# A change to a kernel

A Trainium2 kernel in Tile for eight cores. Each change is traced through the code before it is run; then its result is given, and at the end why.

## The inputs

From the reference program:

~~~python
kernel_name = 'mk_adaln_ffn_d2_seqx_r4_0bfec2'
~~~

The reference program's inputs, by name, type and shape, before any split over the cores:

~~~text
x: bfloat16 [64, 64, 1024]
cond_128: bfloat16 [64, 128]
fside_S_0: bfloat16 [64]
L0_cond_weight: bfloat16 [64, 16, 9]
L0_cond_c_weight: bfloat16 [64, 128]
L0_ffn_base_w: bfloat16 [1024, 1024]
L0_ffn_base_b: bfloat16 [1024]
L0_ffn_A: bfloat16 [64, 1024]
L0_ffn_B: bfloat16 [16, 1024, 64]
L0_ffn_router_w: bfloat16 [16, 1024]
L1_cond_W0: bfloat16 [128, 128]
L1_cond_b0: bfloat16 [128]
L1_cond_W1: bfloat16 [128, 128]
L1_cond_b1: bfloat16 [128]
L1_cond_W2: bfloat16 [128, 8]
L1_cond_b2: bfloat16 [8]
L1_cond_weight: bfloat16 [8, 64, 64, 1]
L1_cond_bias_k: bfloat16 [8, 64]
L1_ffn_base_W: bfloat16 [1024, 1024]
L1_ffn_gate_W: bfloat16 [28, 1024]
L1_ffn_lora_A: bfloat16 [28, 8, 1024]
L1_ffn_lora_B: bfloat16 [28, 1024, 8]
~~~

## The kernel

This version passes the check below.

~~~python
from concourse import bass, mybir
from concourse.libnrt import PhysicalAddress, get_dma_mask_from_physical, logical_to_physical_core_id
BF = mybir.dt.bfloat16
F32 = mybir.dt.float32
ALU = mybir.AluOpType
ACT = mybir.ActivationFunctionType
AX = mybir.AxisListType
CORES = ("core_a", "core_b", "hbm")
def input_shard_spec():
    return {
        "x": (CORES, None, None),
        "cond_128": (CORES, None),
        "L0_ffn_base_w": (CORES, None),
        "L0_ffn_A": (CORES, None),
        "L0_ffn_router_w": (CORES, None),
        "L0_ffn_B": (CORES, None, None),
        "L1_ffn_base_W": (CORES, None),
        "L1_ffn_gate_W": (None, CORES),
        "L1_ffn_lora_A": (None, None, CORES),
        "L1_ffn_lora_B": (None, CORES, None),
    }
def kernel(tc, ins, outs):
    nc = tc.nc
    out = outs[0]
    NT = 4
    with (
        nc.allow_low_precision("bf16 activations"),
        nc.allow_non_contiguous_dma("small strided loads"),
        tc.tile_pool(name="const", bufs=1) as cp,
        tc.tile_pool(name="work", bufs=2) as wp,
        tc.tile_pool(name="acc", bufs=4, space=bass.MemoryType.PSUM) as accp,
        tc.tile_pool(name="tp", bufs=2, space=bass.MemoryType.PSUM) as tpp,
        tc.tile_pool(name="sm", bufs=2, space=bass.MemoryType.PSUM) as smp,
    ):
        def acc():
            return accp.tile([128, 512], F32, tag="acc", name="acc")
        def tpb():
            return tpp.tile([128, 1024], BF, tag="tp", name="tpb")
        def sm():
            return smp.tile([128, 512], F32, tag="sm", name="smp")
        def accb():
            return accp.tile([128, 1024], BF, tag="acc", name="accb")
        def ct(shape, dt, name):
            return cp.tile(shape, dt, name=name, tag=name)
        xp = [ct([128, 1032], BF, f"xp{t}") for t in range(NT)]
        cw = ct([64, 144], BF, "cw")
        cwp = ct([64, 23, 16], BF, "cwp")
        nw = cp.tile([128, 1024], BF, name="nw", tag="n2k", bufs=4)
        nar = cp.tile([10, 1024], BF, name="nar", tag="n2k", bufs=4)
        nB = cp.tile([128, 2, 512], BF, name="nB", tag="n2k", bufs=4)
        nW = cp.tile([128, 1024], BF, name="nW", tag="n2k", bufs=4)
        nla = ct([112, 2, 128], BF, "nla")
        ng_ = ct([28, 128], BF, "ng")
        nlb = ct([28, 1024], BF, "nlb")
        nlT = ct([128, 8, 28], BF, "nlT")
        cnat = ct([8, 128], BF, "cnat")
        ccw = ct([64, 128], BF, "ccw")
        fsb = ct([128, 64], BF, "fsb")
        w0 = ct([128, 128], BF, "w0")
        w1 = ct([128, 128], BF, "w1")
        w2 = ct([128, 8], BF, "w2")
        b0 = ct([128, 1], BF, "b0")
        b1 = ct([128, 1], BF, "b1")
        b2 = ct([8, 8], BF, "b2")
        bk = ct([8, 64], BF, "bk")
        wd = ct([128, 4, 64], BF, "wd")
        wd2 = ct([128, 4, 2, 64], BF, "wd2")
        bbb = ct([128, 1024], BF, "bbb")
        T = ct([128, 2, 8, 64], BF, "T")
        ident = ct([128, 128], BF, "ident")
        i64 = ct([128, 64], BF, "i64")
        m16 = ct([128, 16], BF, "m16")
        mg8 = ct([128, 8], BF, "mg8")
        sel = ct([8, 4, 2, 64], BF, "sel")
        Sx = [ct([128, 8, 130], BF, f"Sx{t}") for t in range(NT)]
        BD = ct([128, 4, 128], BF, "BD")
        dum = ct([1, 8], BF, "dum")
        W1 = ct([128, 8, 1104], BF, "W1")
        W2 = ct([128, 8, 1024], BF, "W2")
        W3 = ct([128, 8, 1532], BF, "W3")
        S1 = ct([128, 1104], BF, "S1")
        S2 = ct([128, 1024], BF, "S2")
        S3 = ct([128, 1532], BF, "S3")
        OG = [ct([128, 7, 1024], BF, f"OG{t}") for t in range(NT)]
        ots = [ct([128, 1024], BF, f"ot{t}") for t in range(NT)]
        st = {}
        E = mybir.EngineType
        with tc.collective(
            replica_groups=[list(range(8))],
            shared_outs=[W1[:], W2[:], W3[:], *[o[:] for o in OG]],
            sems=12,
        ) as cc, tc.manual_schedule(engines={E.PE, E.DVE, E.Activation, E.Pool, E.SP}):
            xf = ins["x"].rearrange("n c l -> (n c) l")
            la = ins["L1_ffn_lora_A"].rearrange("e r d -> (e r) d")
            def ldx(t):
                nc.sync.dma_start(out=xp[t][:, 4:1028], in_=xf[t * 128:(t + 1) * 128, :])
            nc.sync.dma_start(out=cw[:], in_=ins["L0_cond_weight"].rearrange("o c k -> o (c k)"))
            nc.scalar.dma_start(out=nw[:], in_=ins["L0_ffn_base_w"][:, :])
            ldx(0)
            nc.scalar.dma_start(out=nar[0:8, :], in_=ins["L0_ffn_A"][:, :])
            nc.scalar.dma_start(out=nar[8:10, :], in_=ins["L0_ffn_router_w"][:, :])
            ldx(1)
            nc.gpsimd.memset(ident[:], 0.0)
            nc.gpsimd.affine_select(
                out=ident[:], in_=ident[:], compare_op=ALU.not_equal, fill=1.0, base=0,
                pattern=[[-1, 128]], channel_multiplier=1)
            nc.gpsimd.dma_start(out=cnat[:], in_=ins["cond_128"][:, :])
            nc.gpsimd.dma_start(out=ccw[:], in_=ins["L0_cond_c_weight"][:, :])
            nc.gpsimd.dma_start(out=fsb[:], in_=ins["fside_S_0"][:].partition_broadcast(128))
            nc.sync.dma_start(out=w0[:], in_=ins["L1_cond_W0"][:, :])
            nc.sync.dma_start(out=b0[:], in_=ins["L1_cond_b0"][:].unsqueeze(1))
            nc.sync.dma_start(out=w1[:], in_=ins["L1_cond_W1"][:, :])
            nc.sync.dma_start(out=b1[:], in_=ins["L1_cond_b1"][:].unsqueeze(1))
            ldx(2)
            nc.sync.dma_start(
                out=nB[:], in_=ins["L0_ffn_B"].rearrange("e (p i) r -> p e (i r)", i=8))
            ldx(3)
            nc.sync.dma_start(out=w2[:], in_=ins["L1_cond_W2"][:, :])
            nc.sync.dma_start(out=b2[:], in_=ins["L1_cond_b2"][:].partition_broadcast(8))
            nc.sync.dma_start(out=bk[:], in_=ins["L1_cond_bias_k"][:, :])
            nc.sync.dma_start(
                out=wd[:], in_=ins["L1_cond_weight"].rearrange("(h k) o i u -> (k o) h (i u)", k=2))
            nc.sync.dma_start(out=nW[:], in_=ins["L1_ffn_base_W"][:, :])
            nc.sync.dma_start(out=nla[:], in_=la.rearrange("(q p) d -> p q d", q=2))
            nc.sync.dma_start(out=ng_[:], in_=ins["L1_ffn_gate_W"][:, :])
            nc.sync.dma_start(out=nlb[:], in_=ins["L1_ffn_lora_B"].rearrange("e o r -> e (o r)"))
            nc.sync.dma_start(out=bbb[:], in_=ins["L0_ffn_base_b"][:].partition_broadcast(128))
            nc.vector.memset(dum[:], 0.0)
            nc.vector.memset(cwp[:], 0.0)
            for t in range(NT):
                nc.vector.memset(xp[t][:, 0:4], 0.0)
                nc.vector.memset(xp[t][:, 1028:1032], 0.0)
            nc.vector.memset(BD[:], 0.0)
            nc.scalar.activation(out=dum[:], in_=dum[:], func=ACT.Gelu)
            nc.gpsimd.memset(sel[:], 1.0)
            nc.gpsimd.affine_select(
                out=sel[:], in_=sel[:], compare_op=ALU.is_equal, fill=0.0, base=0,
                pattern=[[-2, 4], [-1, 2], [0, 64]], channel_multiplier=1)
            nc.gpsimd.memset(S3[96:128, 1276:1532], 0.0)
            nc.vector.tensor_copy(out=cwp[:, 7:16, :], in_=cw[:].rearrange("o (c k) -> o k c", k=9))
            nc.vector.tensor_tensor(out=i64[:], in0=ident[:, 0:64], in1=ident[:, 64:128], op=ALU.add)
            nc.vector.reduce_sum(out=m16[:], in_=ident[:].rearrange("p (g c) -> p c g", c=16), axis=AX.X)
            nc.vector.reduce_sum(out=mg8[:], in_=ident[:].rearrange("p (g c) -> p g c", c=16), axis=AX.X)
            pT = tpb()
            for u in range(16):
                nc.tensor.transpose(
                    pT[:, u * 64:(u + 1) * 64], cwp[:, u:u + 8, :].rearrange("o u c -> o (u c)"), ident[0:64, 0:64])
            nc.vector.tensor_copy(out=T[:].rearrange("p b u o -> p (b u o)"), in_=pT[:])
            p1 = accb()
            nwv = nw[:].rearrange("o (j p) -> o p j", p=8)
            narv = nar[:].rearrange("o (j p) -> o p j", p=8)
            for p in range(8):
                nc.tensor.transpose(p1[:, p * 128:(p + 1) * 128], nwv[:, 7 - p, :], ident[:])
            p1b = tpb()
            for p in range(8):
                nc.tensor.transpose(p1b[:, p * 10:(p + 1) * 10], narv[:, 7 - p, :], ident[0:10, 0:10])
            S1v = S1[:].rearrange("j (p f) -> j p f", p=8)
            p1v = p1[:].rearrange("j (p f) -> j p f", p=8)
            nc.scalar.copy(out=S1v[:, 0:4, 0:128], in_=p1v[:, 0:4])
            nc.vector.tensor_copy(out=S1v[:, 4:8, 0:128], in_=p1v[:, 4:8])
            nc.vector.tensor_copy(out=S1v[:, :, 128:138], in_=p1b[:, 0:80].rearrange("j (p f) -> j p f", p=8))
            for h in range(2):
                lo, hi = h * 552, (h + 1) * 552
                inc = cc.remote_dma_broadcast_einops(
                    W1[:, :, lo:hi], S1[:, lo:hi], remote_sem=cc.sems[h], repeat="R p f -> S p R f")
                cc.wait_inc(cc.sems[h], inc, acquire=[W1[:, :, lo:hi]])
            def shard2():
                p2 = accb()
                for i in range(8):
                    nc.tensor.transpose(p2[:, i * 128:(i + 1) * 128], nB2[:, i, :], ident[:])
                S2v = S2[:].rearrange("k (o i) -> k i o", i=8)
                p2v = p2[:].rearrange("k (i o) -> k i o", i=8)
                nc.scalar.copy(out=S2v[:, 0:4], in_=p2v[:, 0:4])
                nc.vector.tensor_copy(out=S2v[:, 4:8], in_=p2v[:, 4:8])
                inc = cc.remote_dma_broadcast_einops(W2[:], S2[:], remote_sem=cc.sems[2], repeat="R p f -> S p R f")
                cc.wait_inc(cc.sems[2], inc, acquire=[W2[:]])
            def shard3():
                p3 = accb()
                for c in range(8):
                    nc.tensor.transpose(p3[:, c * 128:(c + 1) * 128], nW[:, c * 128:(c + 1) * 128], ident[:])
                p3b = tpb()
                nlv = nlb[:].rearrange("e (o r) -> e r o", r=8)
                for r in range(8):
                    nc.tensor.transpose(p3b[:, 512 + r * 28:512 + (r + 1) * 28], nlv[:, r, :], ident[0:28, 0:28])
                for q in range(2):
                    nc.tensor.transpose(p3b[:, q * 112:(q + 1) * 112], nla[:, q, :], ident[0:112, 0:112])
                nc.tensor.transpose(p3b[:, 224:252], ng_[:], ident[0:28, 0:28])
                nc.vector.tensor_copy(out=nlT[:], in_=p3b[:, 512:736].rearrange("o (r e) -> o r e", r=8))
                nc.scalar.copy(out=S3[:, 0:512], in_=p3[:, 0:512])
                nc.vector.tensor_copy(out=S3[:, 512:1024], in_=p3[:, 512:1024])
                nc.scalar.copy(out=S3[:, 1024:1276], in_=p3b[:, 0:252])
            def shard3b():
                p3c = tpb()
                for q in range(2):
                    nc.tensor.transpose(
                        p3c[0:112, q * 128:(q + 1) * 128],
                        nlT[:, 4 * q:4 * q + 4, :].rearrange("o r e -> o (r e)"), ident[:])
                nc.vector.tensor_copy(out=S3[0:112, 1276:1532], in_=p3c[0:112, 0:256])
                inc = cc.remote_dma_broadcast_einops(W3[:], S3[:], remote_sem=cc.sems[3], repeat="R p f -> S p R f")
                cc.wait_inc(cc.sems[3], inc, acquire=[W3[:]])
            cT = ct([128, 72], BF, "cT")
            ctxb = ct([128, 8, 64], F32, "ctxb")
            def ctx():
                pc = tpb()
                nc.tensor.transpose(pc[:, 0:8], cnat[:], ident[0:8, 0:8])
                nc.tensor.transpose(pc[:, 8:72], ccw[:], ident[0:64, 0:64])
                nc.vector.tensor_copy(out=cT[:], in_=pc[:, 0:72])
                cTb = cp.tile([128, 8, 128], BF, name="cTb", tag="bb")
                nc.vector.tensor_copy(out=cTb[:], in_=cT[:, 0:8].unsqueeze(2).broadcast_to([128, 8, 128]))
                st["cTb"] = cTb
            def ctx2():
                px, cTb = acc(), st["cTb"]
                for n in range(8):
                    nc.tensor.matmul(px[:, n * 64:(n + 1) * 64], lhsT=cTb[:, n, :], rhs=cT[:, 8:72], start=True, stop=True)
                nc.vector.tensor_tensor(
                    out=ctxb[:], in0=px[:].rearrange("p (n o) -> p n o", n=8),
                    in1=fsb[:].unsqueeze(1).broadcast_to([128, 8, 64]), op=ALU.add)
            def mlp(i):
                w, b = ((w0, b0), (w1, b1))[i]
                h = cT[:, 0:8] if i == 0 else st["h"]
                ph = sm()
                nc.tensor.matmul(ph[:, 0:8], lhsT=w[:], rhs=h, start=True, stop=True)
                hT_ = ct([128, 8], BF, f"hmlp{i}")
                nc.scalar.activation(out=hT_[:], in_=ph[:, 0:8], func=ACT.Gelu, bias=b[:])
                st["h"] = hT_[:]
            def att_l():
                pa = sm()
                nc.tensor.matmul(pa[0:8, 0:8], lhsT=st["h"], rhs=w2[:], start=True, stop=True)
                al = ct([8, 8], F32, "al")
                nc.vector.tensor_tensor(out=al[:], in0=pa[0:8, 0:8], in1=b2[:], op=ALU.add)
                am = ct([8, 1], F32, "am")
                nc.vector.reduce_max(out=am[:], in_=al[:], axis=AX.X)
                nc.vector.tensor_scalar_mul(out=am[:], in0=am[:], scalar1=-1.0)
                ae = ct([8, 8], F32, "ae")
                asum = ct([8, 1], F32, "asum")
                nc.scalar.activation(out=ae[:], in_=al[:], func=ACT.Exp, bias=am[:], accum_out=asum[:])
                st["ae"] = ae, asum
            def att_s():
                ae, asum = st["ae"]
                nc.vector.reciprocal(out=asum[:], in_=asum[:])
                att = ct([8, 8], BF, "att")
                nc.vector.tensor_scalar_mul(out=att[:], in0=ae[:], scalar1=asum[:])
                st["att"] = att
            aggb = ct([128, 8, 64], F32, "aggb")
            attT = ct([8, 8], BF, "attT")
            D = ct([128, 4, 8, 64], BF, "D")
            def att_t():
                pt = tpb()
                nc.tensor.transpose(pt[0:8, 0:8], st["att"][:], ident[0:8, 0:8])
                nc.vector.tensor_copy(out=attT[:], in_=pt[0:8, 0:8])
                attTb = cp.tile([8, 8, 128], BF, name="attTb", tag="bb")
                nc.vector.tensor_copy(out=attTb[:], in_=attT[:].unsqueeze(2).broadcast_to([8, 8, 128]))
                st["attTb"] = attTb
            def att_b():
                ps = sm()
                for c in range(4):
                    nc.tensor.matmul(ps[:, c * 8:(c + 1) * 8], lhsT=sel[:, c, :, :].rearrange("k h o -> k (h o)"),
                                     rhs=attT[:], start=True, stop=True)
                pb = acc()
                for n in range(8):
                    nc.tensor.matmul(pb[:, n * 64:(n + 1) * 64], lhsT=st["attTb"][:, n, :], rhs=bk[:], start=True, stop=True)
                attb = ct([128, 4, 8], BF, "attb")
                nc.vector.tensor_copy(out=attb[:], in_=ps[:, 0:32].rearrange("p (c n) -> p c n", c=4))
                nc.scalar.copy(out=aggb[:], in_=pb[:].rearrange("p (n o) -> p n o", n=8))
                st["attb"] = attb
            def mix_d(c):
                nc.gpsimd.tensor_tensor(
                    out=D[:, c, :, :], in0=i64[:].unsqueeze(1).broadcast_to([128, 8, 64]),
                    in1=st["attb"][:, c, :].unsqueeze(2).broadcast_to([128, 8, 64]), op=ALU.mult)
            def mix_w():
                pg = acc()
                for c in range(4):
                    nc.tensor.matmul(pg[:], lhsT=wd2[:, c, :, :].rearrange("p d i -> p (d i)"),
                                     rhs=D[:, c, :, :].rearrange("p n o -> p (n o)"), start=(c == 0), stop=(c == 3))
                pgv = pg[:].rearrange("p (t n o) -> p t n o", t=4, n=2)
                nc.vector.tensor_copy(out=BD[0:64, :, 0:64], in_=pgv[0:64, :, 0, :])
                nc.scalar.copy(out=BD[64:128, :, 64:128], in_=pgv[64:128, :, 1, :])
            xb = [xp[t][:, 4:1028] for t in range(NT)]
            def bias_x(t):
                nc.gpsimd.tensor_tensor(out=xb[t], in0=xb[t], in1=bbb[:], op=ALU.add)
            hT = [ct([128, 8, 128], BF, f"hT{t}") for t in range(NT)]
            def conv_a(t):
                pq = accb()
                for q in range(8):
                    nc.tensor.transpose(pq[:, q * 128:(q + 1) * 128], xp[t][:, q:q + 1024:8], ident[:])
                xT = wp.tile([128, 8, 8, 16], BF, tag="xT", name="xT")
                pv = pq[:].rearrange("j (q n c) -> j q n c", q=8, n=8)
                xv = xT[:].rearrange("j n q c -> j q n c")
                ed = wp.tile([128, 8, 16], BF, tag="ed", name="ed")
                nc.vector.tensor_tensor(
                    out=ed[:], in0=xp[t][:, 1024:1032].unsqueeze(2).broadcast_to([128, 8, 16]),
                    in1=m16[:].unsqueeze(1).broadcast_to([128, 8, 16]), op=ALU.mult)
                nc.scalar.copy(out=xv[:, :, 0:4], in_=pv[:, :, 0:4])
                nc.vector.tensor_copy(out=xv[:, :, 4:8], in_=pv[:, :, 4:8])
                st["xT", t] = xT
                st["ed", t] = ed
            def conv_b(t):
                xT = st["xT", t]
                pq2 = tpb()
                for n in range(8):
                    nc.tensor.transpose(
                        pq2[:, n * 128:(n + 1) * 128], xT[:, n, :, :].rearrange("j q c -> j (q c)"), ident[:])
                pe = sm()
                nc.tensor.matmul(pe[:, 0:8], lhsT=st["ed", t][:].rearrange("p q c -> p (q c)"), rhs=mg8[:],
                                 start=True, stop=True)
                pv2 = pq2[:].rearrange("p (n j) -> p n j", n=8)
                nc.scalar.copy(out=Sx[t][:, 4:8, 0:128], in_=pv2[:, 4:8, :])
                nc.vector.tensor_copy(out=Sx[t][:, 0:4, 0:128], in_=pv2[:, 0:4, :])
                nc.vector.tensor_copy(out=Sx[t][:, :, 128:129], in_=pe[:, 0:8].unsqueeze(2))
            def conv_mm(t):
                for n in range(2):
                    po = acc()
                    for g in range(4):
                        for b in range(2):
                            nc.tensor.matmul(
                                po[:, g * 128:(g + 1) * 128].rearrange("j (p o) -> j p o", p=8),
                                lhsT=Sx[t][:, 4 * n + g, b:b + 128],
                                rhs=T[:, b, :, 16 * g:16 * g + 16], start=(b == 0), stop=(b == 1))
                    nc.vector.tensor_tensor(
                        out=hT[t][:, :, n * 64:(n + 1) * 64].rearrange("j p (g o) -> j g p o", g=4),
                        in0=po[:].rearrange("j (g p o) -> j g p o", g=4, p=8),
                        in1=ctxb[:, 2 * t + n, :].rearrange("j (g o) -> j g o", g=4).unsqueeze(2)
                        .broadcast_to([128, 4, 8, 16]),
                        op=ALU.add)
            conv_a(0)
            conv_a(1)
            ctx()
            conv_b(0)
            ctx2()
            mlp(0)
            conv_b(1)
            conv_mm(0)
            conv_a(2)
            mlp(1)
            nB2 = cp.tile([128, 8, 128], BF, name="nB2", tag="n2k", bufs=4)
            nc.gpsimd.tensor_copy(out=nB2[:].rearrange("p i (e r) -> p i e r", e=2),
                                  in_=nB[:].rearrange("p e (i r) -> p i e r", i=8))
            nc.gpsimd.tensor_copy(out=wd2[:], in_=wd[:].unsqueeze(2).broadcast_to([128, 4, 2, 64]))
            conv_mm(1)
            att_l()
            conv_b(2)
            shard2()
            conv_a(3)
            att_s()
            conv_mm(2)
            att_t()
            conv_b(3)
            att_b()
            conv_mm(3)
            bias_x(0)
            mix_d(0)
            mix_d(1)
            W1v = W1[:].rearrange("j r (p f) -> j r p f", p=8)
            x1 = [cp.tile([128, 1024], BF, name=f"x1{t}", tag="n2k", bufs=4) for t in range(NT)]
            yT = [ct([128, 8, 128], BF, f"yT{t}") for t in range(3)]
            def topk_gate(lg, n, eps, scale):
                m8 = wp.tile([128, 8], F32, tag="m8", name="m8")
                nc.vector.max(out=m8[:], in_=lg)
                nm = wp.tile([128, 1], F32, tag="nm", name="nm")
                nc.vector.tensor_scalar_mul(out=nm[:], in0=m8[:, 0:1], scalar1=-1.0)
                E = wp.tile([128, n], F32, tag=f"E{n}", name="E")
                Z = wp.tile([128, 1], F32, tag="Z", name="Z")
                Ev = E[:].rearrange("p (a b) -> p a b", b=lg.shape[2]) if len(lg.shape) == 3 else E[:]
                nc.scalar.activation(out=Ev, in_=lg, func=ACT.Exp, bias=nm[:], accum_out=Z[:])
                Em = wp.tile([128, n], F32, tag=f"Em{n}", name="Em")
                s = wp.tile([128, 1], F32, tag="s", name="s")
                Emv = Em[:].rearrange("p (a b) -> p a b", b=lg.shape[2]) if len(lg.shape) == 3 else Em[:]
                nc.vector.scalar_tensor_tensor(
                    out=Emv, in0=lg, scalar=m8[:, 1:2], in1=Ev, op0=ALU.is_ge, op1=ALU.mult, accum_out=s[:])
                if eps:
                    nc.vector.scalar_tensor_tensor(
                        out=s[:], in0=Z[:], scalar=eps, in1=s[:], op0=ALU.mult, op1=ALU.add)
                r = wp.tile([128, 1], F32, tag="r", name="r")
                nc.vector.reciprocal(out=r[:], in_=s[:])
                nc.vector.tensor_scalar_mul(out=r[:], in0=r[:], scalar1=scale)
                return Em, r
            def logits0(t):
                ps0 = sm()
                pv = ps0[:, 0:80].rearrange("p (r f) -> p r f", r=8)
                for p in range(8):
                    nc.tensor.matmul(pv, lhsT=hT[t][:, p, :], rhs=W1v[:, :, p, 128:138],
                                     start=(p == 0), stop=(p == 7))
                Em, r = topk_gate(pv[:, :, 8:10], 16, 1e-6, 0.5)
                hs = wp.tile([128, 64], BF, tag="hs", name="hs")
                nc.vector.tensor_scalar_mul(
                    out=hs[:].rearrange("p (a b) -> p a b", a=8), in0=pv[:, :, 0:8], scalar1=r[:])
                P = wp.tile([128, 16, 64], BF, tag="P", name="P")
                nc.vector.tensor_tensor(
                    out=P[:], in0=hs[:].unsqueeze(1).broadcast_to([128, 16, 64]),
                    in1=Em[:].unsqueeze(2).broadcast_to([128, 16, 64]), op=ALU.mult)
                st["P", t] = P
            def base0(t, h, ps):
                if (t, h) not in st:
                    st[t, h] = acc()
                av = st[t, h][:].rearrange("p (r f) -> p r f", r=4)
                for p in ps:
                    nc.tensor.matmul(av, lhsT=hT[t][:, p, :], rhs=W1v[:, 4 * h:4 * h + 4, p, 0:128],
                                     start=(p == 0), stop=False)
            def tr_p(t):
                P = st["P", t]
                pp = tpb()
                for c in range(8):
                    nc.tensor.transpose(pp[:, c * 128:(c + 1) * 128],
                                        P[:, 2 * c:2 * c + 2, :].rearrange("p e r -> p (e r)"), ident[:])
                PT = wp.tile([128, 8, 128], BF, tag="PT", name="PT")
                ppv = pp[:].rearrange("p (c m) -> p c m", c=8)
                nc.scalar.copy(out=PT[:, 4:8, :], in_=ppv[:, 4:8, :])
                nc.vector.tensor_copy(out=PT[:, 0:4, :], in_=ppv[:, 0:4, :])
                st["PT", t] = PT
            def delta0(t, h):
                PT, a = st["PT", t], st[t, h]
                for c in range(8):
                    nc.tensor.matmul(a[:], lhsT=PT[:, c, :], rhs=W2[:, c, h * 512:(h + 1) * 512],
                                     start=False, stop=(c == 7))
                nc.vector.tensor_tensor(out=x1[t][:, h * 512:(h + 1) * 512], in0=a[:],
                                        in1=xb[t][:, h * 512:(h + 1) * 512], op=ALU.add)
            def cond1(t):
                y = yT[t % 3]
                for h in range(2):
                    py = acc()
                    for c in range(4):
                        d = 4 * h + c
                        nc.tensor.matmul(py[:, c * 128:(c + 1) * 128], lhsT=x1[t][:, d * 128:(d + 1) * 128],
                                         rhs=BD[:, t, :], start=True, stop=True)
                    nc.vector.tensor_tensor(
                        out=y[:, 4 * h:4 * h + 4, :], in0=py[:].rearrange("p (c m) -> p c m", c=4),
                        in1=aggb[:, 2 * t:2 * t + 2, :].rearrange("p n o -> p (n o)").unsqueeze(1)
                        .broadcast_to([128, 4, 128]), op=ALU.add)
            def logits1(t):
                y = yT[t % 3]
                ps1 = sm()
                for c in range(8):
                    nc.tensor.matmul(ps1[:, 0:252], lhsT=y[:, c, :], rhs=W3[:, c, 1024:1276],
                                     start=(c == 0), stop=(c == 7))
                Em, r = topk_gate(ps1[:, 224:252], 28, 0.0, 2.0)
                G = wp.tile([128, 28], F32, tag="G", name="G")
                nc.vector.tensor_scalar_mul(out=G[:], in0=Em[:], scalar1=r[:])
                H = wp.tile([128, 8, 28], BF, tag="H", name="H")
                nc.vector.tensor_tensor(
                    out=H[:], in0=ps1[:, 0:224].rearrange("p (e r) -> p r e", e=28),
                    in1=G[:].unsqueeze(1).broadcast_to([128, 8, 28]), op=ALU.mult)
                st["H", t] = H
            def base1(t, i, w):
                n = w // 128
                a = acc()
                st["o", t, i] = a
                y = yT[t % 3]
                av = a[:, 0:w].rearrange("p (r f) -> p r f", r=n)
                for c in range(8):
                    nc.tensor.matmul(av, lhsT=y[:, c, :], rhs=W3[:, n * i:n * i + n, c * 128:(c + 1) * 128],
                                     start=(c == 0), stop=False)
            def tr_h(t):
                H = st["H", t]
                pp = tpb()
                for q in range(2):
                    nc.tensor.transpose(pp[0:112, q * 128:(q + 1) * 128],
                                        H[:, 4 * q:4 * q + 4, :].rearrange("p r e -> p (r e)"), ident[:])
                HT = wp.tile([112, 2, 128], BF, tag="HT", name="HT")
                nc.scalar.copy(out=HT[:], in_=pp[0:112, 0:256].rearrange("p (q m) -> p q m", q=2))
                st["HT", t] = HT
            def lora1(t, i, w):
                n = w // 128
                a, HT = st["o", t, i], st["HT", t]
                av = a[:, 0:w].rearrange("p (r f) -> p r f", r=n)
                for q in range(2):
                    nc.tensor.matmul(
                        av, lhsT=HT[:, q, :], rhs=W3[0:112, n * i:n * i + n, 1276 + q * 128:1276 + (q + 1) * 128],
                        start=False, stop=(q == 1))
                nc.vector.tensor_tensor(out=ots[t][:, w * i:w * i + w], in0=a[:, 0:w],
                                        in1=x1[t][:, w * i:w * i + w], op=ALU.add)
            def out1(t, i, w):
                base1(t, i, w)
                lora1(t, i, w)
            base0(0, 0, range(4))
            base0(0, 1, range(4))
            logits0(0)
            base0(0, 0, range(4, 8))
            base0(0, 1, range(4, 8))
            shard3()
            logits0(1)
            base0(1, 0, range(8))
            shard3b()
            tr_p(0)
            base0(1, 1, range(8))
            for t in (1, 2, 3):
                bias_x(t)
                if t < 3:
                    mix_d(t + 1)
            delta0(0, 0)
            tr_p(1)
            delta0(0, 1)
            logits0(2)
            delta0(1, 0)
            mix_w()
            delta0(1, 1)
            cond1(0)
            base0(2, 0, range(8))
            cond1(1)
            base0(2, 1, range(4))
            tr_p(2)
            base0(2, 1, range(4, 8))
            logits1(0)
            delta0(2, 0)
            delta0(2, 1)
            logits0(3)
            logits1(1)
            base1(0, 0, 512)
            tr_h(0)
            cond1(2)
            lora1(0, 0, 512)
            out1(0, 1, 512)
            base0(3, 0, range(8))
            logits1(2)
            base0(3, 1, range(4))
            tr_p(3)
            tr_h(1)
            base0(3, 1, range(4, 8))
            out1(1, 0, 512)
            out1(1, 1, 512)
            tr_h(2)
            out1(2, 0, 512)
            delta0(3, 0)
            delta0(3, 1)
            cond1(3)
            logits1(3)
            out1(2, 1, 512)
            base1(3, 0, 256)
            base1(3, 1, 256)
            tr_h(3)
            lora1(3, 0, 256)
            lora1(3, 1, 256)
            out1(3, 2, 256)
            out1(3, 3, 256)
            pieces = [(0, 0, 1024), (1, 0, 1024), (2, 0, 512), (2, 512, 512)]
            pieces += [(3, 256 * i, 256) for i in range(4)]
            pieces = [(t, lo, w, cc.sems[4 + k]) for k, (t, lo, w) in enumerate(pieces)]
            ov = out.rearrange("(r t n) c l -> r t (n c) l", r=8, t=NT)
            ovr = out.rearrange("(r t n) c l -> t (n c) r l", r=8, t=NT)
            def phys(arm, rank):
                return logical_to_physical_core_id(arm.logical - arm.logical % 8 + rank, arm.node_id_4)
            for arm in tc.SwitchCoreId([mybir.EngineType.Pool, mybir.EngineType.SP], n=256):
                rank = arm.logical % 8
                root = phys(arm, 0)
                if rank:
                    pa = PhysicalAddress.from_phys(root, node_id=arm.node_id_4)
                    for t, lo, w, sem in pieces:
                        cc.remote_dma(
                            OG[t][:, rank - 1, lo:lo + w], ots[t][:, lo:lo + w], remote_sem=sem,
                            pid=pa.pnc, routing_id=pa.rid,
                            dma_engine_mask=get_dma_mask_from_physical(arm.pa.phys, root))
                else:
                    inc = sum(bin(get_dma_mask_from_physical(phys(arm, r), root)).count("1") for r in range(1, 8))
                    for t, lo, w, sem in pieces:
                        nc.sync.dma_start(out=ov[0, t][:, lo:lo + w], in_=ots[t][:, lo:lo + w])
                        cc.wait_inc(sem, inc, acquire=[OG[t][:, :, lo:lo + w]])
                        nc.sync.dma_start(out=ovr[t][:, 1:8, lo:lo + w], in_=OG[t][:, :, lo:lo + w])
~~~

## The check

Each version is built for the chip and then run in the instruction-level simulator with its race detector on. The run must end, and the outputs must be finite and agree with the reference within bounds. A version can fail by a data race, a semaphore race, a deadlock, NaN or inf, wrong values, a read of memory that it has not written, or a refusal by the build. The simulator fills memory that was never written with NaN and refuses most reads of bytes that still belong to an earlier tile. Tile gives a tile its slot at its first write; tiles of one tag take their slots in the order in which the code first writes them, while other ready work may be reordered; a deadlock over slots is found when the kernel is built.

## Change 1, to the kernel above

~~~diff
--- before.py
+++ after.py
@@ -92,14 +92,14 @@
         ) as cc, tc.manual_schedule(engines={E.PE, E.DVE, E.Activation, E.Pool, E.SP}):
             xf = ins["x"].rearrange("n c l -> (n c) l")
             la = ins["L1_ffn_lora_A"].rearrange("e r d -> (e r) d")
-            def ldx(t):
-                nc.sync.dma_start(out=xp[t][:, 4:1028], in_=xf[t * 128:(t + 1) * 128, :])
-            nc.sync.dma_start(out=cw[:], in_=ins["L0_cond_weight"].rearrange("o c k -> o (c k)"))
-            nc.scalar.dma_start(out=nw[:], in_=ins["L0_ffn_base_w"][:, :])
-            ldx(0)
+            def ldx(eng, t):
+                eng.dma_start(out=xp[t][:, 4:1028], in_=xf[t * 128:(t + 1) * 128, :])
+            nc.sync.dma_start(out=nw[:], in_=ins["L0_ffn_base_w"][:, :])
+            nc.scalar.dma_start(out=cw[:], in_=ins["L0_cond_weight"].rearrange("o c k -> o (c k)"))
+            ldx(nc.sync, 0)
             nc.scalar.dma_start(out=nar[0:8, :], in_=ins["L0_ffn_A"][:, :])
             nc.scalar.dma_start(out=nar[8:10, :], in_=ins["L0_ffn_router_w"][:, :])
-            ldx(1)
+            ldx(nc.sync, 1)
             nc.gpsimd.memset(ident[:], 0.0)
             nc.gpsimd.affine_select(
                 out=ident[:], in_=ident[:], compare_op=ALU.not_equal, fill=1.0, base=0,
@@ -111,20 +111,11 @@
             nc.sync.dma_start(out=b0[:], in_=ins["L1_cond_b0"][:].unsqueeze(1))
             nc.sync.dma_start(out=w1[:], in_=ins["L1_cond_W1"][:, :])
             nc.sync.dma_start(out=b1[:], in_=ins["L1_cond_b1"][:].unsqueeze(1))
-            ldx(2)
-            nc.sync.dma_start(
-                out=nB[:], in_=ins["L0_ffn_B"].rearrange("e (p i) r -> p e (i r)", i=8))
-            ldx(3)
             nc.sync.dma_start(out=w2[:], in_=ins["L1_cond_W2"][:, :])
             nc.sync.dma_start(out=b2[:], in_=ins["L1_cond_b2"][:].partition_broadcast(8))
             nc.sync.dma_start(out=bk[:], in_=ins["L1_cond_bias_k"][:, :])
             nc.sync.dma_start(
                 out=wd[:], in_=ins["L1_cond_weight"].rearrange("(h k) o i u -> (k o) h (i u)", k=2))
-            nc.sync.dma_start(out=nW[:], in_=ins["L1_ffn_base_W"][:, :])
-            nc.sync.dma_start(out=nla[:], in_=la.rearrange("(q p) d -> p q d", q=2))
-            nc.sync.dma_start(out=ng_[:], in_=ins["L1_ffn_gate_W"][:, :])
-            nc.sync.dma_start(out=nlb[:], in_=ins["L1_ffn_lora_B"].rearrange("e o r -> e (o r)"))
-            nc.sync.dma_start(out=bbb[:], in_=ins["L0_ffn_base_b"][:].partition_broadcast(128))
             nc.vector.memset(dum[:], 0.0)
             nc.vector.memset(cwp[:], 0.0)
             for t in range(NT):
@@ -137,15 +128,6 @@
                 out=sel[:], in_=sel[:], compare_op=ALU.is_equal, fill=0.0, base=0,
                 pattern=[[-2, 4], [-1, 2], [0, 64]], channel_multiplier=1)
             nc.gpsimd.memset(S3[96:128, 1276:1532], 0.0)
-            nc.vector.tensor_copy(out=cwp[:, 7:16, :], in_=cw[:].rearrange("o (c k) -> o k c", k=9))
-            nc.vector.tensor_tensor(out=i64[:], in0=ident[:, 0:64], in1=ident[:, 64:128], op=ALU.add)
-            nc.vector.reduce_sum(out=m16[:], in_=ident[:].rearrange("p (g c) -> p c g", c=16), axis=AX.X)
-            nc.vector.reduce_sum(out=mg8[:], in_=ident[:].rearrange("p (g c) -> p g c", c=16), axis=AX.X)
-            pT = tpb()
-            for u in range(16):
-                nc.tensor.transpose(
-                    pT[:, u * 64:(u + 1) * 64], cwp[:, u:u + 8, :].rearrange("o u c -> o (u c)"), ident[0:64, 0:64])
-            nc.vector.tensor_copy(out=T[:].rearrange("p b u o -> p (b u o)"), in_=pT[:])
             p1 = accb()
             nwv = nw[:].rearrange("o (j p) -> o p j", p=8)
             narv = nar[:].rearrange("o (j p) -> o p j", p=8)
@@ -164,18 +146,37 @@
                 inc = cc.remote_dma_broadcast_einops(
                     W1[:, :, lo:hi], S1[:, lo:hi], remote_sem=cc.sems[h], repeat="R p f -> S p R f")
                 cc.wait_inc(cc.sems[h], inc, acquire=[W1[:, :, lo:hi]])
+                if h == 0:
+                    ldx(nc.gpsimd, 2)
+            nc.gpsimd.dma_start(
+                out=nB[:], in_=ins["L0_ffn_B"].rearrange("e (p i) r -> p e (i r)", i=8))
+            ldx(nc.gpsimd, 3)
+            nc.gpsimd.dma_start(out=nW[:], in_=ins["L1_ffn_base_W"][:, :])
+            nc.gpsimd.dma_start(out=nla[:], in_=la.rearrange("(q p) d -> p q d", q=2))
+            nc.gpsimd.dma_start(out=ng_[:], in_=ins["L1_ffn_gate_W"][:, :])
+            nc.gpsimd.dma_start(out=nlb[:], in_=ins["L1_ffn_lora_B"].rearrange("e o r -> e (o r)"))
+            nc.gpsimd.dma_start(out=bbb[:], in_=ins["L0_ffn_base_b"][:].partition_broadcast(128))
+            nc.vector.tensor_copy(out=cwp[:, 7:16, :], in_=cw[:].rearrange("o (c k) -> o k c", k=9))
+            nc.vector.tensor_tensor(out=i64[:], in0=ident[:, 0:64], in1=ident[:, 64:128], op=ALU.add)
+            nc.vector.reduce_sum(out=m16[:], in_=ident[:].rearrange("p (g c) -> p c g", c=16), axis=AX.X)
+            nc.vector.reduce_sum(out=mg8[:], in_=ident[:].rearrange("p (g c) -> p g c", c=16), axis=AX.X)
+            pT = tpb()
+            for u in range(16):
+                nc.tensor.transpose(
+                    pT[:, u * 64:(u + 1) * 64], cwp[:, u:u + 8, :].rearrange("o u c -> o (u c)"), ident[0:64, 0:64])
+            nc.vector.tensor_copy(out=T[:].rearrange("p b u o -> p (b u o)"), in_=pT[:])
             def shard2():
                 p2 = accb()
                 for i in range(8):
                     nc.tensor.transpose(p2[:, i * 128:(i + 1) * 128], nB2[:, i, :], ident[:])
                 S2v = S2[:].rearrange("k (o i) -> k i o", i=8)
                 p2v = p2[:].rearrange("k (i o) -> k i o", i=8)
-                nc.scalar.copy(out=S2v[:, 0:4], in_=p2v[:, 0:4])
-                nc.vector.tensor_copy(out=S2v[:, 4:8], in_=p2v[:, 4:8])
+                nc.scalar.mul(out=S2v[:, 0:4], in_=p2v[:, 0:4], mul=0.5)
+                nc.vector.tensor_scalar_mul(out=S2v[:, 4:8], in0=p2v[:, 4:8], scalar1=0.5)
                 inc = cc.remote_dma_broadcast_einops(W2[:], S2[:], remote_sem=cc.sems[2], repeat="R p f -> S p R f")
                 cc.wait_inc(cc.sems[2], inc, acquire=[W2[:]])
             def shard3():
-                p3 = accb()
+                p3 = tpb()
                 for c in range(8):
                     nc.tensor.transpose(p3[:, c * 128:(c + 1) * 128], nW[:, c * 128:(c + 1) * 128], ident[:])
                 p3b = tpb()
@@ -195,7 +196,7 @@
                     nc.tensor.transpose(
                         p3c[0:112, q * 128:(q + 1) * 128],
                         nlT[:, 4 * q:4 * q + 4, :].rearrange("o r e -> o (r e)"), ident[:])
-                nc.vector.tensor_copy(out=S3[0:112, 1276:1532], in_=p3c[0:112, 0:256])
+                nc.vector.tensor_scalar_mul(out=S3[0:112, 1276:1532], in0=p3c[0:112, 0:256], scalar1=2.0)
                 inc = cc.remote_dma_broadcast_einops(W3[:], S3[:], remote_sem=cc.sems[3], repeat="R p f -> S p R f")
                 cc.wait_inc(cc.sems[3], inc, acquire=[W3[:]])
             cT = ct([128, 72], BF, "cT")
@@ -322,38 +323,10 @@
                         in1=ctxb[:, 2 * t + n, :].rearrange("j (g o) -> j g o", g=4).unsqueeze(2)
                         .broadcast_to([128, 4, 8, 16]),
                         op=ALU.add)
-            conv_a(0)
-            conv_a(1)
-            ctx()
-            conv_b(0)
-            ctx2()
-            mlp(0)
-            conv_b(1)
-            conv_mm(0)
-            conv_a(2)
-            mlp(1)
-            nB2 = cp.tile([128, 8, 128], BF, name="nB2", tag="n2k", bufs=4)
-            nc.gpsimd.tensor_copy(out=nB2[:].rearrange("p i (e r) -> p i e r", e=2),
-                                  in_=nB[:].rearrange("p e (i r) -> p i e r", i=8))
-            nc.gpsimd.tensor_copy(out=wd2[:], in_=wd[:].unsqueeze(2).broadcast_to([128, 4, 2, 64]))
-            conv_mm(1)
-            att_l()
-            conv_b(2)
-            shard2()
-            conv_a(3)
-            att_s()
-            conv_mm(2)
-            att_t()
-            conv_b(3)
-            att_b()
-            conv_mm(3)
-            bias_x(0)
-            mix_d(0)
-            mix_d(1)
             W1v = W1[:].rearrange("j r (p f) -> j r p f", p=8)
             x1 = [cp.tile([128, 1024], BF, name=f"x1{t}", tag="n2k", bufs=4) for t in range(NT)]
             yT = [ct([128, 8, 128], BF, f"yT{t}") for t in range(3)]
-            def topk_gate(lg, n, eps, scale):
+            def topk_gate(lg, n, eps):
                 m8 = wp.tile([128, 8], F32, tag="m8", name="m8")
                 nc.vector.max(out=m8[:], in_=lg)
                 nm = wp.tile([128, 1], F32, tag="nm", name="nm")
@@ -372,7 +345,6 @@
                         out=s[:], in0=Z[:], scalar=eps, in1=s[:], op0=ALU.mult, op1=ALU.add)
                 r = wp.tile([128, 1], F32, tag="r", name="r")
                 nc.vector.reciprocal(out=r[:], in_=s[:])
-                nc.vector.tensor_scalar_mul(out=r[:], in0=r[:], scalar1=scale)
                 return Em, r
             def logits0(t):
                 ps0 = sm()
@@ -380,7 +352,7 @@
                 for p in range(8):
                     nc.tensor.matmul(pv, lhsT=hT[t][:, p, :], rhs=W1v[:, :, p, 128:138],
                                      start=(p == 0), stop=(p == 7))
-                Em, r = topk_gate(pv[:, :, 8:10], 16, 1e-6, 0.5)
+                Em, r = topk_gate(pv[:, :, 8:10], 16, 1e-6)
                 hs = wp.tile([128, 64], BF, tag="hs", name="hs")
                 nc.vector.tensor_scalar_mul(
                     out=hs[:].rearrange("p (a b) -> p a b", a=8), in0=pv[:, :, 0:8], scalar1=r[:])
@@ -432,21 +404,20 @@
                 for c in range(8):
                     nc.tensor.matmul(ps1[:, 0:252], lhsT=y[:, c, :], rhs=W3[:, c, 1024:1276],
                                      start=(c == 0), stop=(c == 7))
-                Em, r = topk_gate(ps1[:, 224:252], 28, 0.0, 2.0)
-                G = wp.tile([128, 28], F32, tag="G", name="G")
-                nc.vector.tensor_scalar_mul(out=G[:], in0=Em[:], scalar1=r[:])
+                Em, r = topk_gate(ps1[:, 224:252], 28, 0.0)
                 H = wp.tile([128, 8, 28], BF, tag="H", name="H")
-                nc.vector.tensor_tensor(
-                    out=H[:], in0=ps1[:, 0:224].rearrange("p (e r) -> p r e", e=28),
-                    in1=G[:].unsqueeze(1).broadcast_to([128, 8, 28]), op=ALU.mult)
+                nc.vector.scalar_tensor_tensor(
+                    out=H[:], in0=ps1[:, 0:224].rearrange("p (e r) -> p r e", e=28), scalar=r[:],
+                    in1=Em[:].unsqueeze(1).broadcast_to([128, 8, 28]), op0=ALU.mult, op1=ALU.mult)
                 st["H", t] = H
-            def base1(t, i, w):
+            def base1(t, i, w, cs=range(8)):
                 n = w // 128
-                a = acc()
-                st["o", t, i] = a
+                if ("o", t, i) not in st:
+                    st["o", t, i] = acc()
+                a = st["o", t, i]
                 y = yT[t % 3]
                 av = a[:, 0:w].rearrange("p (r f) -> p r f", r=n)
-                for c in range(8):
+                for c in cs:
                     nc.tensor.matmul(av, lhsT=y[:, c, :], rhs=W3[:, n * i:n * i + n, c * 128:(c + 1) * 128],
                                      start=(c == 0), stop=False)
             def tr_h(t):
@@ -471,22 +442,50 @@
             def out1(t, i, w):
                 base1(t, i, w)
                 lora1(t, i, w)
+            conv_a(0)
+            conv_a(1)
+            ctx()
+            conv_b(0)
+            ctx2()
+            mlp(0)
+            conv_b(1)
+            conv_mm(0)
+            mlp(1)
+            conv_mm(1)
+            att_l()
+            conv_a(2)
+            att_s()
+            conv_b(2)
+            att_t()
+            conv_mm(2)
+            att_b()
             base0(0, 0, range(4))
             base0(0, 1, range(4))
+            nB2 = cp.tile([128, 8, 128], BF, name="nB2", tag="n2k", bufs=4)
+            nc.vector.tensor_copy(out=nB2[:].rearrange("p i (e r) -> p i e r", e=2),
+                                  in_=nB[:].rearrange("p e (i r) -> p i e r", i=8))
+            shard2()
+            conv_a(3)
             logits0(0)
+            conv_b(3)
             base0(0, 0, range(4, 8))
             base0(0, 1, range(4, 8))
-            shard3()
+            conv_mm(3)
+            nc.gpsimd.tensor_copy(out=wd2[:], in_=wd[:].unsqueeze(2).broadcast_to([128, 4, 2, 64]))
+            bias_x(0)
+            mix_d(0)
+            mix_d(1)
             logits0(1)
             base0(1, 0, range(8))
-            shard3b()
             tr_p(0)
             base0(1, 1, range(8))
+            shard3()
             for t in (1, 2, 3):
                 bias_x(t)
                 if t < 3:
                     mix_d(t + 1)
             delta0(0, 0)
+            shard3b()
             tr_p(1)
             delta0(0, 1)
             logits0(2)
@@ -504,10 +503,9 @@
             delta0(2, 1)
             logits0(3)
             logits1(1)
-            base1(0, 0, 512)
             tr_h(0)
             cond1(2)
-            lora1(0, 0, 512)
+            out1(0, 0, 512)
             out1(0, 1, 512)
             base0(3, 0, range(8))
             logits1(2)
@@ -521,9 +519,11 @@
             out1(2, 0, 512)
             delta0(3, 0)
             delta0(3, 1)
+            base1(2, 1, 512, range(4))
             cond1(3)
+            base1(2, 1, 512, range(4, 8))
             logits1(3)
-            out1(2, 1, 512)
+            lora1(2, 1, 512)
             base1(3, 0, 256)
             base1(3, 1, 256)
             tr_h(3)
~~~

### Trace

1. The diff in order.
 - `ldx` takes an engine. `nw` moves to the sync queue and `cw` to scalar.
 - The loads of `xp[2]`, `xp[3]`, `nB`, `nW`, `nla`, `ng_`, `nlb` and `bbb` move to gpsimd, with `ldx(nc.gpsimd, 2)` between the two W1 broadcasts.
 - The `cwp`/`i64`/`m16`/`mg8`/`pT`/`T` block moves behind the W1 broadcasts.
 - `shard2` scales by 0.5, `shard3` takes `p3` from tag tp, and `shard3b` scales by 2.0.
 - `topk_gate` loses `scale`, and `G` merges into a `scalar_tensor_tensor`.
 - `base1` gains `cs`, and the conv/att/base0/shard calls are reordered. `nB2` is copied on vector.
 - `base1(2,1)` is split round `cond1(3)`, and `base1(0,0)` moves after `cond1(2)`.

2. Moved loads: does every reader still follow its writer? `nw`, `nar` and `ident` are written before the transposes into `p1` and `p1b`. `xp[2]` is loaded before `conv_a(2)`, `xp[3]` before `conv_a(3)`, `nB` before the `nB2` copy, `nW`/`nla`/`ng_`/`nlb` before `shard3`, and `bbb` before `bias_x(0)`. The edge memsets write columns 0:4 and 1028:1032, while the load writes 4:1028, so nothing overlaps. These are plain loads; the Trainium skill's DMA page permits them from GpSimd and reserves only transposes for SP/ACT. All have contiguous last runs.

3. Moved setup block: `cwp` is zeroed earlier on vector, then columns 7:16 are copied from `cw`. The 16 transposes read `cwp[:, u:u+8]`, with u=15 reaching row 22 of 23. `T`, `m16` and `mg8` have first readers in `conv_a(0)`, `conv_b(0)` and `conv_mm(0)`, all later. `i64` is first read in `mix_d(0)`. Nothing in the W1 block reads them, so this closes.

4. W1 arrival: `base0(0,0,range(4))` reads W1 columns p·138+0:128 for p=0..3, up to 542, inside half 0 (0:552). The later p=4..7 calls read half 1. Both `wait_inc` calls acquire their halves before these reads. Semaphores 0 to 3 and 4 to 11 keep one use each.

5. Could cores wait on each other in a ring? PE now needs W1 in `base0(0,0)` before the `shard2` transposes. Each core sends both W1 halves from `S1`, which depends only on its own `nw`/`nar`. The W2 send then needs W1 only. `shard3b` sits after `delta0(0,0)`, so the W3 send needs W2 from all cores, and each W2 send precedes any need for W3. The first W3 reader is `logits1(0)`, after `shard3b`. The order W1, W2, W3 has no back edge. If the wait holds Pool, the loads behind it feed only conv 2, conv 3 and later work, and no W1 send depends on those. Closed.

6. Tag acc, four slots. Are slots rotated or taken when free? The old code first-writes (3,0), (3,1), o(1,0), o(1,1), o(2,0) before `delta0(3,0)`; strict rotation would put the fifth on the live first slot, so slots come from whichever is free. Now `base0(0,0)` and `base0(0,1)` hold 2. `shard2` `p2` makes 3 and `conv_a(3)` `pq` makes 4. `conv_mm(3)` takes two `po` tiles, needing `p2` and `pq` evacuated; their copies on scalar and vector come earlier in those queues and need no later PE work. `logits0(0)` uses sm. Then `base0(1,0)` and `base0(1,1)` follow the `po` adds: live 4.

7. With four held, does anything request a fifth before `delta0(0,0)`? `shard3` would have, but `p3 = tpb()` takes tp. `delta0(0,0)` frees one and `delta0(0,1)` another. After `delta0(1,0)`, `mix_w` has three free. `cond1(0)` follows `delta0(1,1)`. No cycle.

8. Tag tp, two slots: `tr_p(0)`'s `pp` is read by its copies, then `p3` and `p3b` take both as slots free. `p3c` in `shard3b` needs `p3` or `p3b` released; the copies into `S3` and `nlT` were queued inside `shard3`, before it. `p3c` transposes read `nlT`, already copied. `p3` is [128,1024] bf16, 2048 bytes, one bank. Its scalar and vector readers share a bank, which Tile serialises. Closed.

9. Tag n2k, four slots: first writes go `nw`, `nar`, `nB`, `nW`, `nB2`, then `x1[0..3]`. `nB2` takes the slot of `nw` or `nar`, both finished after the W1 transposes. `nB` ends at the `nB2` copy, `nB2` at `shard2`, and `nW` at `shard3`, all before `delta0(0,0)` writes `x1[0]`. Tag bb: `cTb` is last read in `ctx2`, before `attTb`. Closed.

10. Work pool: `xT` and `ed` never exceed two live: conv_a 0,1; conv_b 0,1; then a2,b2,a3,b3. `P` has 0,1, with both `tr_p` before `logits0(2)`. `H` has 0,1, then `tr_h(0)` before `logits1(2)`. `tr_h(1)` and `tr_h(2)` precede `logits1(3)`. Fine.

11. Scales: formerly r was 0.5/(s+εZ), multiplying `hs`, then `P`, then W2. Now all of `S2` (i 0:4 scalar, 4:8 vector) is halved, and W2 is read only in `delta0`. Formerly 2/s multiplied H; now `S3[0:112, 1276:1532]` is doubled, read only by `lora1`. The gate and lora A columns 1024:1276 stay unscaled. Powers of two agree even in rounding.

12. New operands: the `scalar_tensor_tensor` has one PSUM tensor (`ps1`), an SBUF fp32 `Em`, an SBUF fp32 `r` and a bf16 SBUF output; all start in quadrant 0. The PSUM page's one-PSUM-input limit holds. `in0` [128,8,28] matches broadcast `Em`. `nc.scalar.mul` reads bf16 PSUM, which is allowed; its `mul=` keyword is not shown in a signature, though the operation exists. The vector `nB2` copy is SBUF to SBUF.

13. Split `base1(2,1)`: c=0 carries start, c=4..7 do not, and `st` retains the tile. `cond1(3)` uses other banks, so its starts clear nothing there. It writes `yT[0]` while the split reads `yT[2]`. `lora1(2,1)` closes the sum, reading HT of tile 2 before `tr_h(3)`. `bias_x(0)` still follows `conv_a(0)`, and `bias_x(3)` follows `conv_a(3)`; `wd2` and all four `mix_d` precede `mix_w`.

14. Nothing found fails. The riskiest new access is the pair of `po` tiles in `conv_mm(3)` beside two open base0 sums, closed by the prior evacuations of `p2` and `pq`; then W3's later send, closed by the W1, W2, W3 order. A small doubt stays on gpsimd loads between remote sends. The forecast is a pass.

Verdict before the run: it passes the check (chance of passing: 85 in 100).

### Result

The version passed the check.

## Why change 1 passed

A near version deadlocked:

~~~text
concourse.bass_interp.DeadlockException: Deadlock detected!
Tile accb_644 (needed by I-645, InstMatmult from kernel.py::181) is waiting for a slot of tag 'acc' of pool 'acc' (bufs=4); all of that tag's slots are held by acc_477, acc_482, acc_614, acc_635.
If the tiles on a line above must be live at the same time, raise bufs= for their tag or give some of them another tag.
Core 0, ins I-646, InstMatmult from kernel.py::181 deadlocked waiting for instruction I-645, InstMatmult from kernel.py::181 to start in instruction I-646
Core 0, ins I-647, InstMatmult from kernel.py::181 deadlocked waiting for instruction I-645, InstMatmult from kernel.py::181 to start in instruction I-647
[cut]
~~~

From that version to this one:

~~~diff
--- before.py
+++ after.py
@@ -177,5 +177,5 @@
                 cc.wait_inc(cc.sems[2], inc, acquire=[W2[:]])
             def shard3():
-                p3 = accb()
+                p3 = tpb()
                 for c in range(8):
                     nc.tensor.transpose(p3[:, c * 128:(c + 1) * 128], nW[:, c * 128:(c + 1) * 128], ident[:])
~~~

The tightest place is `shard3()`, which change 1 moves behind `base0(1, 1, range(8))`. By then four accumulators of tag `acc` are open: `base0(0, 0, ...)`, `base0(0, 1, ...)`, `base0(1, 0, ...)` and `base0(1, 1, ...)`. Each lives until its `delta0` reads it. The first of those, `delta0(0, 0)`, comes after `shard3()` in the code, and the manual schedule keeps that PE order. With `bufs=4`, no fifth tile fits.

`p3 = tpb()` puts the transposes of `nW` in tag `tp` (two slots). There `pp` of `tr_p(0)` is drained by copies already queued. `p3c` comes later, after the copies out of `p3` and `p3b`.

The near version has `p3 = accb()`. Its message says `accb_644`, needed by I-645, waits for tag `acc` while `acc_477`, `acc_482`, `acc_614` and `acc_635` hold all four slots. The gaps between these numbers match the code: one number for each tile and each instruction from `base0(0, 0, range(4))` to `base0(0, 1, range(4))`, and from `base0(1, 0, range(8))` through `tr_p(0)` and `base0(1, 1, range(8))` to `p3`. They are the four sums above. I-646 and I-647 come from the same line 181, so they are further transposes of `p3`, and they wait behind I-645. `delta0(0, 0)`, which would free a slot, is also behind them. The slot rule comes from the message and the settled statement on Tile.

Before change 1, `p3 = accb()` was safe because `shard3()` preceded `base0(1, 0, range(8))`, with only two base sums open. The deadlock is found at build, so nothing reaches a chip.

The trace in hindsight. Step 7 decided it: four sums are held, and "`shard3` would have, but `p3 = tpb()` takes tp". Recounting gives the same: four of four slots until `delta0(0, 0)`, then three free after `delta0(1, 0)`. Step 8's tp count holds as well.



Step 14 ranks the `po` pair of `conv_mm(3)` as riskiest, but the near run shows that the slot of `p3` was. Step 5's conditional "If the wait holds Pool" is settled by the tools: `cc.wait_inc` by default executes nothing and holds no engine. The result settles that the build takes the `mul=` keyword of step 12, and that the gpsimd loads of step 14 pass this check. The chip was not run.

To carry over. When a block that takes a PSUM tile is moved along the PE order, count the tiles of its tag still open at the new place, and check that the instruction freeing one does not stand behind the block's own first write.
